# A change to a kernel

A Trainium2 kernel in Tile. Each change is traced through the code before it is run; then its result is given, and at the end why.

## The inputs

From the reference program:

~~~python
kernel_name = 'mk_adaln_d2_jaxref_r8_fb59f9'
~~~

The reference program's inputs, by name, type and shape:

~~~text
L0_attn_x: float32 [32, 256, 128]
L0_attn_w_dk: float32 [128, 128]
L0_attn_b_dk: float32 [128]
L0_attn_w_dv: float32 [128, 128]
L0_attn_b_dv: float32 [128]
L0_attn_w_uk: float32 [128, 128]
L0_attn_b_uk: float32 [128]
L0_attn_w_uv: float32 [128, 128]
L0_attn_b_uv: float32 [128]
L0_attn_w_o: float32 [128, 128]
L0_attn_b_o: float32 [128]
L0_ffn_gate_w: float32 [128, 8]
L0_ffn_w1: float32 [8, 128, 512]
L0_ffn_w2: float32 [8, 512, 128]
L0_ffn_w3: float32 [8, 128, 512]
L0_c: float32 [32, 128]
L0_wmod: float32 [128, 768]
L1_attn_in_proj_w: float32 [512, 128]
L1_attn_out_proj_w: float32 [128, 256]
L1_attn_conv_w_f: float32 [256, 4]
L1_attn_conv_b_f: float32 [256]
L1_attn_x_proj_w_f: float32 [40, 256]
L1_attn_dt_w_f: float32 [256, 8]
L1_attn_dt_b_f: float32 [256]
L1_attn_A_log_f: float32 [256, 16]
L1_attn_D_f: float32 [256]
L1_attn_conv_w_b: float32 [256, 4]
L1_attn_conv_b_b: float32 [256]
L1_attn_x_proj_w_b: float32 [40, 256]
L1_attn_dt_w_b: float32 [256, 8]
L1_attn_dt_b_b: float32 [256]
L1_attn_A_log_b: float32 [256, 16]
L1_attn_D_b: float32 [256]
L1_attn_ln1_g: float32 [128]
L1_attn_ln1_b: float32 [128]
L1_attn_ln_g: float32 [128]
L1_attn_ln_b: float32 [128]
L1_attn_kan_coef: float32 [2, 128, 128, 8]
L1_ffn_gate_w: float32 [128, 8]
L1_ffn_gate_b: float32 [8]
L1_ffn_w1: float32 [8, 128, 512]
L1_ffn_b1: float32 [8, 512]
L1_ffn_w2: float32 [8, 512, 128]
L1_ffn_b2: float32 [8, 128]
L1_c: float32 [32, 128]
L1_wmod: float32 [128, 768]
~~~

## The kernel

This version passes the check below. Parts that the changes do not touch are left out, as marked.

~~~python
import itertools
import math
from contextlib import ExitStack
import numpy as np
import concourse.bacc as bacc
import concourse.bass as bass
import concourse.tile as tile
from concourse import mybir
from concourse.bass_utils import run_bass_kernel_spmd
from concourse.masks import make_identity, make_upper_triangular
F32 = mybir.dt.float32
U32 = mybir.dt.uint32
AF = mybir.ActivationFunctionType
ALU = mybir.AluOpType
AX = mybir.AxisListType
PSUM = bass.MemoryType.PSUM
DRAM = bass.MemoryType.DRAM
P = 128
D = 128
T = 256
H = 16
DH = 8
HP = 32
E = 8
FF = 512
NF = FF // P
CAP = 80
LAST = 16
FIN_X, FIN_G, FIN_S = D, 2 * D, 3 * D
FIN = 3 * D + 1
CHUNKS = 7 * (4,) + (2, 2)
BR = 2 * P
WID = D + 2
WBUF = 3
ROW = 2 * FF + NF * D
DI = 256
NB = DI // P
# ... lines 38 to 44 left out
MOD = 6 * D
SA, CA, GA, SB, CB, GB = range(6)
ROUND = 12582912.0
BIG = 1.0e30
MANUAL = {mybir.EngineType.PE, mybir.EngineType.Activation, mybir.EngineType.DVE, mybir.EngineType.Pool}
TURN = 6.283185
COLS = {}
for _name, _n in (
    ("b_dk", 1), ("b_dv", 1),
# ... lines 54 to 59 left out
def body(ctx: ExitStack, tc: tile.TileContext, a: dict, out: bass.AP):
    nc = tc.nc
    n_b = a["x"].shape[0]
    n_t = n_b * T // P
    n_p = n_b // 2
    def pool(stack, name, bufs=1, space=None):
        return stack.enter_context(tc.tile_pool(name=name, bufs=bufs, **({"space": space} if space else {})))
# ... lines 67 to 69 left out
    ident = const.tile([P, P], F32, tag="ident", name="ident")
    make_identity(nc, ident)
    mhalf = const.tile([P, 4], F32, tag="mhalf", name="mhalf")
# ... lines 73 to 77 left out
    def col(name, i=0, n=1):
        at = COLS[name][0] + i
        return cols[:, at : at + n]
    iota_e = const.tile([P, E], F32, tag="iota_e", name="iota_e")
    nc.gpsimd.iota(iota_e[:], pattern=[[1, E]], base=0, channel_multiplier=0, allow_small_or_imprecise_dtypes=True)
    xs = []
# ... lines 84 to 88 left out
    mods = []
    with ExitStack() as st:
        mp = pool(st, "modp", 2)
        mps = pool(st, "modps", 2, PSUM)
        for layer in range(2):
            wmod = mp.tile([P, MOD], F32, tag="wmod", name="wmod")
            nc.sync.dma_start(wmod[:], a[f"wmod{layer}"])
            cT = mp.tile([P, n_b], F32, tag="cT", name="cT")
            nc.sync.dma_start(cT[:], a[f"cT{layer}"])
            sc = mp.tile([P, n_b], F32, tag="sc", name="sc")
            nc.scalar.activation(sc[:], cT[:], AF.Silu)
            mod = mp.tile([n_b, MOD], F32, tag="mod", name="mod")
            for half in range(2):
                ps = mps.tile([n_b, MOD // 2], F32, tag="ps", name="ps")
                cut = slice(half * MOD // 2, (half + 1) * MOD // 2)
                nc.tensor.matmul(ps[:], sc[:], wmod[:, cut], start=True, stop=True)
                nc.vector.tensor_copy(mod[:, cut], ps[:])
            for which in (CA, CB):
                cut = mod[:, which * D : (which + 1) * D]
                nc.vector.tensor_scalar(cut, cut, 1.0, None, ALU.add)
            for which in (GA, GB):
                cut = mod[:, which * D : (which + 1) * D]
                sign = mp.tile([n_b, D], F32, tag="sign", name="sign")
                nc.vector.tensor_scalar(sign[:], cut, 0.0, 2.0, ALU.is_ge, ALU.mult)
                nc.vector.tensor_scalar(sign[:], sign[:], -1.0, None, ALU.add)
                size = mp.tile([n_b, D], F32, tag="size", name="size")
                nc.scalar.activation(size[:], cut, AF.Abs)
                nc.vector.tensor_scalar(size[:], size[:], 0.25, None, ALU.max)
                nc.vector.tensor_tensor(cut, sign[:], size[:], ALU.mult)
# ... lines 118 to 136 stand in the diff
    def tiles(t, n):
        return t.rearrange("p (b t) d -> p b t d", b=n)
    def transposed(ps, src, n):
        for t in range(n):
            nc.tensor.transpose(ps[:, t * P : (t + 1) * P], src[:, t, :], ident[:])
    names, named = itertools.count(), ""
    def over_e(v, n):
        return v.unsqueeze(2).to_broadcast([P, n, E])
    def restart(prefix):
        nonlocal names, named
        names, named = itertools.count(), prefix
    def wide(pl, n=n_t):
        k = f"{named}w{next(names)}"
        return pl.tile([P, n, E], F32, tag=k, name=k)
    def thin(pl, n=n_t):
        k = f"{named}t{next(names)}"
        return pl.tile([P, n], F32, tag=k, name=k)
    def first_max(pl, v, n=n_t):
        m = thin(pl, n)
        nc.vector.tensor_reduce(m[:], v[:], AX.X, ALU.max)
        eq = wide(pl, n)
        nc.vector.tensor_tensor(eq[:], v[:], over_e(m[:], n), ALU.is_equal)
        at = wide(pl, n)
        nc.vector.tensor_scalar(at[:], eq[:], -float(E), float(E), ALU.mult, ALU.add)
        nc.vector.tensor_tensor(at[:], at[:], iota_e[:].unsqueeze(1).to_broadcast([P, n, E]), ALU.add)
        first = thin(pl, n)
        nc.vector.tensor_reduce(first[:], at[:], AX.X, ALU.min)
        nc.vector.tensor_tensor(eq[:], at[:], over_e(first[:], n), ALU.is_equal)
        return m, eq
    upper = const.tile([P, P], F32, tag="upper", name="upper")
# ... lines 167 to 175 stand in the diff
        nc.vector.tensor_copy(tots[:], ps[:].rearrange("p (t e) -> p e t", e=E))
        cont = pl.tile([P, E, n], F32, tag=f"cont{k}", name=f"cont{k}")
        nc.gpsimd.memset(cont[:], 1.0)
        nc.gpsimd.memset(cont[:, :, 0:1], 0.0)
        so_far = pl.tile([P, E, n], F32, tag=f"sofar{k}", name=f"sofar{k}")
        nc.vector.tensor_tensor_scan(
            so_far[:].rearrange("p e t -> p (e t)"),
            cont[:].rearrange("p e t -> p (e t)"),
            tots[:].rearrange("p e t -> p (e t)"),
            0.0,
            ALU.mult,
# ... lines 187 to 193 stand in the diff
    n_blocks = 2 * n_tok // BR + E - 1
    layer0 = ctx.enter_context(ExitStack())
    rc = pool(layer0, "r_const")
    rh = pool(layer0, "r_h")
    rt = pool(layer0, "r_t")
    rs = pool(layer0, "r_s", 2)
    gate0 = rc.tile([P, E], F32, tag="gate0", name="gate0")
# ... lines 201 to 205 left out
    blank = rc.tile([P, FILL, WID], F32, tag="blank", name="blank")
    nc.gpsimd.memset(blank[:], 0.0)
    nc.gpsimd.memset(blank[:, :, D : D + 1], float(4 * n_tok))
    def blanked(part, parts):
        n = room // P // FILL // parts
        flat = rows_in[0:room, :].rearrange("(p a k) w -> p a (k w)", p=P, k=FILL)
        ins = nc.scalar.dma_start(
            flat[:, part * n : (part + 1) * n, :],
            blank[:].rearrange("p k w -> p (k w)").unsqueeze(1).to_broadcast([P, n, FILL * WID]),
        )
        blanks.append(ins.ins.name)
        if part == 0:
            nc.scalar.dma_start(rows_in[room:, :].rearrange("(p k) w -> p k w", k=2), blank[:, 0:2, :])
    ids = rc.tile([P, n_t], F32, tag="ids", name="ids")
    nc.gpsimd.iota(ids[:], pattern=[[P, n_t]], base=0, channel_multiplier=1, allow_small_or_imprecise_dtypes=True)
    ids2 = rc.tile([P, n_t], F32, tag="ids2", name="ids2")
    nc.gpsimd.tensor_scalar(ids2[:], ids[:], float(n_tok), None, ALU.add)
    filled = rc.tile([P, E], F32, tag="filled", name="filled")
    nc.gpsimd.iota(
        filled[:], pattern=[[n_tok, E]], base=-1, channel_multiplier=0, allow_small_or_imprecise_dtypes=True
    )
    groups = {"in": [], "out": []}
    sync = mybir.DependencyInfo(mybir.DependencyClass.Sync, mybir.DependencyReason.DATA)
    blanks = []
    def scattered(group, **args):
        ins = nc.gpsimd.indirect_dma_start(in_offset=None, **args).ins
        tc.declare_no_dep(ins, group=group, reason="rows of their own")
        tc.add_to_no_dep_group(group, ins)
        for b in blanks if group == "in" else ():
            tc.add_manual_dep(ins, b, sync, reason="blank rows first")
        groups[group].append(ins.name)
# ... lines 237 to 243 stand in the diff
        lg = rt.tile([P, n, E], F32, tag=k + "lg", name="lg")
        for i in range(n // 4):
            p = first // 2 + i
            mod = rs.tile([P, 2, 2 * D], F32, tag="mod", name="mod")
# ... lines 248 to 265 stand in the diff
                )
            nc.vector.tensor_copy(lg[:, 4 * i : 4 * i + 4, :].rearrange("p t e -> p (t e)"), ps[:, : 4 * E])
            yield
        restart(k)
        mag = wide(rt, n)
        nc.scalar.activation(mag[:], lg[:], AF.Abs)
        def multiplier(to, m, base):
            far = wide(rt, n)
            nc.vector.tensor_tensor(far[:], mag[:], over_e(m[:], n), ALU.max)
            diff = wide(rt, n)
            nc.vector.tensor_tensor(diff[:], lg[:], over_e(m[:], n), ALU.subtract)
            nc.vector.scalar_tensor_tensor(far[:], far[:], 0.02, diff[:], ALU.mult, ALU.add)
            nc.vector.tensor_scalar(far[:], far[:], 0.0, None, ALU.is_ge)
            ex = wide(rt, n)
            nc.vector.tensor_tensor(ex[:], base[:], over_e(m[:], n), ALU.subtract)
            nc.scalar.activation(ex[:], ex[:], AF.Exp)
            nc.vector.tensor_tensor(ex[:], ex[:], far[:], ALU.mult)
            tot = thin(rt, n)
            nc.vector.tensor_reduce(tot[:], ex[:], AX.X, ALU.add)
            nc.vector.reciprocal(to, tot[:])
        of_t = slice(2 * first, 2 * first + n)
        for to, of in zip(hs, (ids, ids2)):
            nc.gpsimd.tensor_copy(to[:, :, D], of[:, of_t])
        m1, hot1 = first_max(rt, lg, n)
        yield
        multiplier(hs[0][:, :, D + 1], m1, lg)
        yield
        rest = wide(rt, n)
        nc.vector.tensor_scalar(rest[:], hot1[:], -BIG, None, ALU.mult)
        nc.vector.tensor_tensor(rest[:], rest[:], lg[:], ALU.add)
        m2, hot2 = first_max(rt, rest, n)
        yield
        multiplier(hs[1][:, :, D + 1], m2, rest)
# ... lines 299 to 305 stand in the diff
        nc.vector.tensor_tensor(
            at[:], before[:].rearrange("p e t -> p t e"), within.rearrange("p (t e) -> p t e", e=E), ALU.add
        )
        rows_at = []
        for i, hot_i in enumerate((hot1, hot2)):
            nc.vector.tensor_tensor(hot_i[:], hot_i[:], at[:], ALU.mult)
            row = thin(rt, n)
            nc.vector.tensor_reduce(row[:], hot_i[:], AX.X, ALU.add)
            row_u = rt.tile([P, n], U32, tag=f"{k}row{i}", name=f"{k}row{i}")
            nc.vector.tensor_copy(row_u[:], row[:])
            rows_at.append(row_u)
        yield
        for t in range(n):
            for row_u, h in zip(rows_at, hs):
# ... lines 320 to 324 left out
                )
            yield
    with ExitStack() as st:
# ... lines 328 to 496 stand in the diff
                )
# ... lines 498 to 533 stand in the diff
        op = pool(st, "b_op", 4)
        ps_m = pool(st, "b_psm", 2, PSUM)
        ps_h = pool(st, "b_psh", 2, PSUM)
        ps_o = pool(st, "b_pso", 2, PSUM)
# ... lines 538 to 541 left out
            iota_k[:], pattern=[[1, n_blocks]], base=0, channel_multiplier=0, allow_small_or_imprecise_dtypes=True
        )
        empty = bc.tile([P, E], F32, tag="empty", name="empty")
# ... lines 545 to 551 stand in the diff
        nc.vector.tensor_tensor(blocks[:], filled[:], empty[:], ALU.subtract)
        nc.vector.tensor_scalar(blocks[:], blocks[:], 1.0 / BR, 0.5 - 0.5 / BR, ALU.mult, ALU.add)
        nc.vector.tensor_scalar(blocks[:], blocks[:], ROUND, None, ALU.add)
# ... lines 555 to 558 left out
        nc.vector.tensor_tensor(
            past[:],
            iota_k[:].unsqueeze(2).to_broadcast([P, n_blocks, E]),
            upto[:].unsqueeze(1).to_broadcast([P, n_blocks, E]),
            ALU.is_ge,
        )
        of = thin(bc, n_blocks)
        nc.vector.tensor_reduce(of[:], past[:], AX.X, ALU.add)
        nc.vector.tensor_tensor(past[:], past[:], blocks[:].unsqueeze(1).to_broadcast([P, n_blocks, E]), ALU.mult)
        at = thin(bc, n_blocks)
        nc.vector.tensor_reduce(at[:], past[:], AX.X, ALU.add)
        nc.vector.tensor_tensor(at[:], iota_k[:], at[:], ALU.subtract)
        nc.vector.tensor_scalar(at[:], at[:], float(P), None, ALU.mult)
        nc.vector.scalar_tensor_tensor(at[:], of[:], float(n_tok // 2), at[:], ALU.mult, ALU.add)
# ... lines 573 to 587 left out
        for j in range(n_blocks):
# ... lines 589 to 610 left out
            hT = bp.tile([P, BR], F32, tag="hT", name="hT")
# ... lines 612 to 625 left out
            for t in range(2):
                for c in range(NF):
                    f = 2 * FF + c * D
                    nc.tensor.matmul(
# ... lines 630 to 634 left out
                        skip_group_check=True,
# ... lines 636 to 656 left out
    rt = pool(ctx, "d_rt")
    def choose(c, bank):
# ... lines 659 to 675 left out
        _, hot = first_max(rt, pr, n)
        flat_hot = hot[:].rearrange("p t e -> p (t e)")
        yield
        ps = bank()
# ... lines 680 to 696 left out
        before = rt.tile([P, n, E], F32, tag="before", name="before")
        nc.vector.tensor_tensor(before[:].rearrange("p t e -> p e t"), upto[:], tots[:], ALU.subtract)
        yield
        ps = bank()
        nc.tensor.matmul(ps[:, :P], flat_hot, upper[:], start=True, stop=False, skip_group_check=True)
        nc.tensor.matmul(
# ... lines 703 to 707 left out
            skip_group_check=True,
# ... lines 709 to 715 left out
    with ExitStack() as st:
        wc = pool(st, "wc")
        sp = pool(st, "c_sp", 2)
# ... lines 719 to 722 left out
        ps_y = pool(st, "c_psy", 1, PSUM)
        ps_m = pool(st, "c_psm", 1, PSUM)
        y_bank = ps_y.tile([P, 2, T], F32, tag="y", name="y")
        m_bank = ps_m.tile([P, 2, T], F32, tag="m", name="m")
        turns = iter(range(10**6))
# ... lines 728 to 765 left out
        for i in range(2 * NB):
# ... lines 767 to 772 left out
            nc.vector.tensor_scalar(skip[:, i, :], ident[:], col("D", i), None, ALU.mult)
        das = []
        for d in range(2):
            das.append([wc.tile([P, 2, 2, T], F32, tag=f"da{d}{i}", name=f"da{d}{i}") for i in range(3)])
# ... lines 777 to 783 left out
        nc.vector.tensor_scalar(turn[:, 0:1], col("ln_g"), 1.0 / (2 * math.pi), None, ALU.mult)
        nc.vector.tensor_scalar(turn[:, 1:2], col("ln_b"), 1.0 / (2 * math.pi), None, ALU.mult)
# ... lines 786 to 788 left out
        def half_bank():
            return m_bank[:, next(turns) % 2, :]
        def vector_of(mod, i):
# ... lines 792 to 817 stand in the diff
            of_two = sp.tile([P, 2, 2, D], F32, tag="of_two", name="of_two", bufs=1)
            for i in range(2):
                of_i = rows_out[i * n_tok + b * T : i * n_tok + (b + 1) * T, :]
                reads("out", nc.sync.dma_start(of_two[:, i], of_i.rearrange("(t p) d -> p t d", p=P)))
            gb = sp.tile([P, D], F32, tag="gb0", name="gb0", bufs=1)
            nc.sync.dma_start(gb[:], mods[0][b, GB * D : (GB + 1) * D].partition_broadcast(P))
            mod = sp.tile([P, 2 * D], F32, tag="mod_a", name="mod_a", bufs=1)
            nc.sync.dma_start(mod[:], mods[1][b, 0 : 2 * D].partition_broadcast(P))
            yield
            nc.gpsimd.tensor_tensor(of_two[:, 0], of_two[:, 0], of_two[:, 1], ALU.add)
            nc.gpsimd.tensor_tensor(of_two[:, 0], of_two[:, 0], vector_of(gb, 0), ALU.mult)
            yield
# ... lines 830 to 841 stand in the diff
            nc.scalar.activation(oT[:], ps[:], AF.Identity, scale=col("ln1_g"), bias=col("ln1_b"))
            yield
            sz = sp.tile([P, NB, T], F32, tag="sz", name="sz", bufs=3)
            for n in range(NB):
                ps = half_bank()
                at = DI + n * P
                nc.tensor.matmul(ps[:], in_w[:, at : at + P], oT[:], start=True, stop=True)
                nc.scalar.copy(sz[:, n, :], ps[:])
            yield
            xc = sp.tile([P, 2, NB, T], F32, tag="xc", name="xc")
            for d in range(2):
                for n in range(NB):
                    ps = half_bank()
                    for c in range(DC - 1, -1, -1):
                        s = DC - 1 - c
                        to = ps[:, s:T] if d == 0 else ps[:, 0 : T - s]
                        of = oT[:, 0 : T - s] if d == 0 else oT[:, s:T]
                        nc.tensor.matmul(
                            to, taps[:, d, n, c, :], of, start=(s == 0), stop=(c == 0), skip_group_check=True
# ... lines 861 to 867 left out
            for d in range(2):
                for i in range(2):
                    ps = half_bank()
                    for n in range(NB):
                        nc.tensor.matmul(
# ... lines 873 to 877 left out
                            skip_group_check=True,
# ... lines 879 to 882 left out
            for d in range(2):
                ps = half_bank()
                for n in range(NB):
                    nc.tensor.matmul(
# ... lines 887 to 891 left out
                        skip_group_check=True,
# ... lines 893 to 910 left out
            ready[b] = h, sz, xc, dt, u, bc
        FRONT = 25
        def back(b, h, ys):
            x = row_of(b)
            mod = sp.tile([P, 4 * D], F32, tag="mod_b", name="mod_b")
            nc.sync.dma_start(mod[:], mods[1][b, GA * D : (GB + 1) * D].partition_broadcast(P))
            ps = half_bank()
            for t in range(2):
                for i in range(2 * NB):
                    nc.tensor.matmul(
# ... lines 921 to 925 left out
                        skip_group_check=True,
                    )
# ... lines 928 to 934 stand in the diff
            nc.scalar.activation(w[:], ps[:], AF.Identity, scale=turn[:, 0:1], bias=turn[:, 1:2])
            yield
# ... lines 937 to 939 left out
            for cut in halves:
# ... lines 941 to 943 left out
                nc.scalar.activation(m[:, cut], r[:, cut], AF.Identity, bias=rounds[:, 0:1])
                nc.scalar.activation(m[:, cut], m[:, cut], AF.Identity, bias=rounds[:, 1:2])
                yield
                nc.gpsimd.tensor_tensor(r[:, cut], r[:, cut], m[:, cut], ALU.subtract)
# ... lines 948 to 950 left out
            for cut in halves:
                nc.scalar.activation(r[:, cut], r[:, cut], AF.Sin, scale=TURN)
                nc.scalar.activation(m[:, cut], m[:, cut], AF.Sin, scale=-TURN, bias=halfpi[:])
            yield
            for k in range(0, GRID, 2):
                ps = half_bank()
                for t in range(2):
                    for i in (k, k + 1):
                        for j, of in enumerate((m, r)):
                            nc.tensor.matmul(
                                ps[:, t * D : (t + 1) * D],
                                of[:, i, t * P : (t + 1) * P],
# ... lines 963 to 965 left out
                                skip_group_check=True,
# ... lines 967 to 969 left out
            nc.gpsimd.tensor_tensor(h[:], h[:], vector_of(mod, 0), ALU.mult)
            nc.gpsimd.tensor_tensor(x, x, h[:], ALU.add)
            to = slice(b * T, (b + 1) * T)
            fin = fin_d[to, :].rearrange("(t p) w -> p t w", p=P)
            ins = nc.sync.dma_start(out_rows[to, :].rearrange("(t p) d -> p t d", p=P), x)
            stored.append(ins.ins.name)
            nc.sync.dma_start(fin[:, :, FIN_X : FIN_X + D], x)
# ... lines 977 to 983 stand in the diff
            yield
            ps = half_bank()
            transposed(ps, h2, 2)
            h2T = one.tile([P, T], F32, tag="h2T", name="h2T")
            nc.scalar.copy(h2T[:], ps[:])
            yield
            ps = half_bank()
# ... lines 991 to 994 left out
            at = 2 * b % (2 * LAST)
            nc.vector.tensor_copy(lg[:, at : at + 2, :].rearrange("p t e -> p (t e)"), ps[:, : 2 * E])
            done = 2 * (b + 1)
            if done % LAST == 0 and done < n_t:
                yield
                yield from choose(done // LAST - 1, half_bank)
        UNITS = 2 * NB * 2 * 2
        PER_Y = UNITS // (2 * NB)
        n_u = n_b * UNITS
        class Unit:
            def __init__(self, k):
# ... lines 1006 to 1008 left out
                qs, rows = divmod(i % PER_Y, 2)
# ... lines 1010 to 1017 left out
        def spread_out(k_a, k_u):
            work = []
# ... lines 1020 to 1027 left out
            for i in range(4):
                for of in work:
                    to, lhs, rhs = of[i]
# ... lines 1031 to 1044 left out
        def scanned(k):
            e = live[k]
            step = 1 if e.d == 0 else -1
            e.hs = big.tile([P, 4, T], F32, tag="hs", name="hs")
# ... lines 1049 to 1060 left out
        def gathered(k):
            pair = [live.pop(k), live.pop(k + 1)]
            e = pair[0]
            y = sums[k // PER_Y] = y_bank[:, k // PER_Y % 2, :]
            if k % PER_Y == 0:
                nc.tensor.matmul(
# ... lines 1067 to 1071 left out
                    skip_group_check=True,
                )
            for i in range(4):
                for of in pair:
                    j, r, p, q = of.groups[i]
                    nc.tensor.matmul(
# ... lines 1078 to 1082 left out
                        skip_group_check=True,
                    )
        gated = {}
        streams = []
        def gate_y(i):
            b, at = divmod(i, 2 * NB)
# ... lines 1089 to 1094 left out
        with tc.manual_schedule(engines=MANUAL):
# ... lines 1096 to 1116 left out
    with ExitStack() as st:
        wd = pool(st, "wd")
        sp = pool(st, "d_sp", 4)
        ps_m = pool(st, "d_psm", 3, PSUM)
# ... lines 1121 to 1132 left out
        def a_bank():
            return ps_m.tile([P, 512], F32, tag="m", name="m")
        for _ in choose(n_t // LAST - 1, a_bank):
# ... lines 1136 to 1140 left out
        at = wd.tile([P, E], F32, tag="at", name="at")
# ... lines 1142 to 1157 left out
        for half in range(4):
# ... lines 1159 to 1174 left out
        for e in range(E):
            of = fin[:CAP, e, :]
# ... lines 1177 to 1204 left out
            for name in stored:
                tc.add_manual_dep(ins, name, sync, reason="behind the residual's rows")
def laid_out(v):
# ... lines 1208 to 1223 left out
    inv = (np.float32(1.0) / np.float32(10000.0) ** (np.arange(0, DH, 2, dtype=np.float32) / np.float32(DH))).astype(
# ... lines 1225 to 1297 left out
~~~

## The check

Each version is built for the chip and then run in the instruction-level simulator with its race detector on. The run must end, and the outputs must be finite and agree with the reference within bounds. A version can fail by a data race, a semaphore race, a deadlock, NaN or inf, wrong values, a read of memory that it has not written, or a refusal by the build. The simulator fills memory that was never written with NaN and refuses most reads of bytes that still belong to an earlier tile. Tile gives a tile its slot at its first write; tiles of one tag take their slots in the order in which the code first writes them, while other ready work may be reordered; a deadlock over slots is found when the kernel is built. The race detector takes semaphore waits and drains, with what follows from them, as order. Queue order serves between TensorE's matmuls and transposes, except in the row-tile case below; on another engine it does not order a compute instruction's write after an earlier compute instruction's read, whatever the distance. It also counts as data races, when nothing orders them, two engines on one PSUM bank and 32-partition quadrant, reads included; two matmuls from different row tiles of one tiling mode into one bank and quadrant; and two Pool instructions in which different Q7 cores both read or both write the same 16 partitions, the cores being counted from each operand's start partition. A wait on an engine's compute instruction covers its earlier compute instructions. Most reads of SBUF or PSUM bytes last written under another tensor's name are refused, padding included.

## Change 1, to the kernel above

~~~diff
--- before.py
+++ after.py
@@ -118,19 +118,6 @@
             mod_d = scratch.tile([n_b, MOD], F32, tag=f"mod{layer}", name=f"mod{layer}")
             nc.sync.dma_start(mod_d[:], mod[:])
             mods.append(mod_d)
-    def norm(sp, to, src, eps, n=4):
-        st6 = sp.tile([P, n, 6], F32, tag="st6", name="st6")
-        mv = sp.tile([P, n, 2], F32, tag="mv", name="mv")
-        for t in range(n):
-            nc.vector.bn_stats(st6[:, t, :], src[:, t, :])
-            nc.vector.bn_aggr(mv[:, t, :], st6[:, t, :])
-        rstd = sp.tile([P, n], F32, tag="rstd", name="rstd")
-        nc.vector.tensor_scalar(rstd[:], mv[:, :, 1], eps, None, ALU.add)
-        nc.gpsimd.tensor_tensor(rstd[:], rstd[:], mhalf[:, :n], ALU.pow)
-        for t in range(n):
-            nc.vector.tensor_scalar(
-                to[:, t, :], src[:, t, :], mv[:, t, 0:1], rstd[:, t : t + 1], ALU.subtract, ALU.mult
-            )
     def per_row(mod, which, n):
         v = mod[:, :, which * D : (which + 1) * D]
         return v.unsqueeze(2).to_broadcast([P, n, 2, D])
@@ -167,9 +154,9 @@
     make_upper_triangular(nc, upper[:])
     ones = const.tile([P, P], F32, tag="ones", name="ones")
     nc.gpsimd.memset(ones[:], 1.0)
-    def running(pl, ps_m, hot, n):
+    def running(pl, bank, hot, n):
         flat_hot = hot[:].rearrange("p t e -> p (t e)")
-        ps = ps_m.tile([P, 512], F32, tag="m", name="m")[:, : n * E]
+        ps = bank()[:, : n * E]
         nc.tensor.matmul(ps[:], ones[:], flat_hot, start=True, stop=True)
         k = f"{named}{next(names)}"
         tots = pl.tile([P, E, n], F32, tag=f"tots{k}", name=f"tots{k}")
@@ -187,7 +174,7 @@
             ALU.add,
         )
         nc.vector.tensor_tensor(tots[:], so_far[:], tots[:], ALU.subtract)
-        ps = ps_m.tile([P, 512], F32, tag="m", name="m")[:, : n * E]
+        ps = bank()[:, : n * E]
         nc.tensor.matmul(ps[:], upper[:], flat_hot, start=True, stop=True)
         return tots, so_far, ps
     n_tok = n_b * T
@@ -237,7 +224,28 @@
     def reads(group, ins):
         for name in groups[group]:
             tc.add_manual_dep(ins.ins, name, sync, reason="scattered rows")
-    def routed(first, n_rows, ps_m):
+    def normed(sp, to, src, eps, n=2):
+        st6 = sp.tile([P, n, 6], F32, tag=f"st6_{n}", name="st6", bufs=3)
+        mv = sp.tile([P, n, 2], F32, tag=f"mv_{n}", name="mv", bufs=3)
+        for t in range(n):
+            nc.vector.bn_stats(st6[:, t, :], src[:, t, :])
+        for t in range(n):
+            nc.vector.bn_aggr(mv[:, t, :], st6[:, t, :])
+        yield
+        rstd = sp.tile([P, n], F32, tag=f"rstd_{n}", name="rstd", bufs=3)
+        off = sp.tile([P, n], F32, tag=f"off_{n}", name="off", bufs=3)
+        nc.gpsimd.tensor_scalar(rstd[:], mv[:, :, 1], eps, None, ALU.add)
+        nc.gpsimd.tensor_tensor(rstd[:], rstd[:], mhalf[:, :n], ALU.pow)
+        nc.gpsimd.tensor_tensor(off[:], mv[:, :, 0], rstd[:], ALU.mult)
+        nc.gpsimd.tensor_scalar(off[:], off[:], -1.0, None, ALU.mult)
+        yield
+        for t in range(n):
+            nc.scalar.activation(
+                to[:, t, :], src[:, t, :], AF.Identity, scale=rstd[:, t : t + 1], bias=off[:, t : t + 1]
+            )
+            if t % 2 == 1:
+                yield
+    def routed(first, n_rows, bank):
         n = 2 * n_rows
         k = f"{n}_"
         hs = [rh.tile([P, n, WID], F32, tag=f"h{i}_{n}", name=f"h{i}_{n}") for i in range(2)]
@@ -248,18 +256,18 @@
             for j in range(2):
                 nc.sync.dma_start(mod[:, j, :], mods[0][2 * p + j, SB * D : (CB + 1) * D].partition_broadcast(P))
             h = hs[0][:, 4 * i : 4 * i + 4, 0:D]
-            norm(rs, h, xs[p], 1e-5)
-            yield
+            yield from normed(rs, h, xs[p], 1e-5, 4)
             nc.gpsimd.tensor_tensor(tiles(h, 2), tiles(h, 2), per_row(mod, CB - SB, 2), ALU.mult)
             nc.gpsimd.tensor_tensor(tiles(h, 2), tiles(h, 2), per_row(mod, 0, 2), ALU.add)
             yield
-            ps = ps_m.tile([P, 512], F32, tag="m", name="m")
-            transposed(ps, h, 4)
             hT = rs.tile([P, 512], F32, tag="hT", name="hT")
-            nc.scalar.copy(hT[:], ps[:])
-            nc.scalar.copy(hs[1][:, 4 * i : 4 * i + 4, 0:D], h)
-            yield
-            ps = ps_m.tile([P, 512], F32, tag="m", name="m")
+            for j in range(2):
+                ps = bank()
+                transposed(ps, h[:, 2 * j : 2 * j + 2, :], 2)
+                nc.scalar.copy(hT[:, j * T : (j + 1) * T], ps)
+                nc.scalar.copy(hs[1][:, 4 * i + 2 * j : 4 * i + 2 * j + 2, 0:D], h[:, 2 * j : 2 * j + 2, :])
+                yield
+            ps = bank()
             for t in range(4):
                 nc.tensor.matmul(
                     ps[:, t * E : (t + 1) * E], hT[:, t * P : (t + 1) * P], gate0[:], start=True, stop=True
@@ -299,7 +307,7 @@
         yield
         hot = wide(rt, n)
         nc.vector.tensor_tensor(hot[:], hot1[:], hot2[:], ALU.add)
-        before, so_far, within = running(rt, ps_m, hot, n)
+        before, so_far, within = running(rt, bank, hot, n)
         nc.vector.tensor_tensor(before[:], before[:], filled[:].unsqueeze(2).to_broadcast([P, E, n]), ALU.add)
         nc.vector.tensor_tensor(filled[:], filled[:], so_far[:, :, n - 1], ALU.add)
         at = wide(rt, n)
@@ -328,169 +336,194 @@
         wa = pool(st, "wa")
         pads = pool(st, "pads")
         sp = pool(st, "a_sp", 2)
-        ap1 = pool(st, "a_1", 1)
-        pp = pool(st, "a_p", 3)
-        ps_s = pool(st, "a_pss", 3, PSUM)
-        ps_m = pool(st, "a_psm", 2, PSUM)
-        wdk, wdv, wuk, wuv, wo = (wa.tile([P, D], F32, tag=n, name=n) for n in ("wdk", "wdv", "wuk", "wuv", "wo"))
-        for t, n in ((wdk, "w_dk"), (wdv, "w_dv"), (wuk, "w_uk"), (wuv, "w_uv"), (wo, "w_o")):
+        ps_e = pool(st, "a_pse", 1, PSUM)
+        ps_x = pool(st, "a_psx", 2, PSUM)
+        ps_y = pool(st, "a_psy", 1, PSUM)
+        ps_m = pool(st, "a_psm", 1, PSUM)
+        o_bank = ps_y.tile([P, 2, T], F32, tag="o", name="o")
+        m_bank = ps_m.tile([P, 2, T], F32, tag="m", name="m")
+        turns = itertools.count()
+        def half_bank():
+            return m_bank[:, next(turns) % 2, :]
+        wuk, wuv, wo = (wa.tile([P, D], F32, tag=n, name=n) for n in ("wuk", "wuv", "wo"))
+        downs = [wa.tile([P, D], F32, tag=n, name=n) for n in ("wdk", "wdv")]
+        for t, n in (*zip(downs, ("w_dk", "w_dv")), (wuk, "w_uk"), (wuv, "w_uv"), (wo, "w_o")):
             nc.sync.dma_start(t[:], a[n])
         rows = wa.tile([P, 3, D], F32, tag="rows", name="rows")
         nc.sync.dma_start(rows[:].rearrange("p a d -> p (a d)"), a["rows"].partition_broadcast(P))
-        cosT = wa.tile([P, 4, DH], F32, tag="cosT", name="cosT")
-        sinT = wa.tile([P, 4, DH], F32, tag="sinT", name="sinT")
-        nc.sync.dma_start(cosT[:], a["cos"])
-        nc.sync.dma_start(sinT[:], a["sin"])
-        padded = []
-        for i in range(2):
-            three = [pads.tile([P, 4, H, HP], F32, tag=f"{n}{i}", name=f"{n}{i}") for n in ("q", "k", "v")]
-            for t in three:
+        cosT = wa.tile([P, 2, DH], F32, tag="cosT", name="cosT")
+        sinT = wa.tile([P, 2, DH], F32, tag="sinT", name="sinT")
+        nc.sync.dma_start(cosT[:], a["cos"][:, 0:2])
+        nc.sync.dma_start(sinT[:], a["sin"][:, 0:2])
+        w_kv = wa.tile([P, 2, D], F32, tag="w_kv", name="w_kv")
+        for i, (down, up, bias) in enumerate(((downs[0], wuk, "b_dk"), (downs[1], wuv, "b_dv"))):
+            ps = half_bank()
+            nc.tensor.transpose(ps[:, :P], down[:], ident[:])
+            downT = wa.tile([P, P], F32, tag=f"downT{i}", name=f"downT{i}")
+            nc.vector.tensor_copy(downT[:], ps[:, :P])
+            ps = half_bank()
+            nc.tensor.matmul(ps[:, :D], downT[:], up[:], start=True, stop=True)
+            nc.vector.tensor_copy(w_kv[:, i, :], ps[:, :D])
+            ps = half_bank()
+            nc.tensor.matmul(ps[:, :D], col(bias).to_broadcast([P, P]), up[:], start=True, stop=True)
+            nc.vector.tensor_tensor(rows[:, i, :], rows[:, i, :], ps[:, :D], ALU.add)
+        padded = {}
+        for n, bufs in (("q", 4), ("k", 2), ("v", 4)):
+            padded[n] = [pads.tile([P, 2, H, HP], F32, tag=f"{n}{i}", name=f"{n}{i}") for i in range(bufs)]
+            for t in padded[n]:
                 nc.gpsimd.memset(t[:], 0.0)
-            for t in three[1:]:
-                nc.gpsimd.memset(t[:, :, :, DH : DH + 1], 1.0)
-            padded.append(three)
-        cosB = cosT[:].unsqueeze(2).to_broadcast([P, 4, H, DH])
+                if n != "q":
+                    nc.gpsimd.memset(t[:, :, :, DH : DH + 1], 1.0)
+        def pad(n, b):
+            return padded[n][b % len(padded[n])]
+        cosB = cosT[:].unsqueeze(2).to_broadcast([P, 2, H, DH])
         half = DH // 2
         def rope(to, src):
-            turned = ap1.tile([P, 4, H, DH], F32, tag="turned", name="turned")
+            turned = sp.tile([P, 2, H, DH], F32, tag="turned", name="turned")
             nc.gpsimd.tensor_tensor(to[:, :, :, 0:DH], src, cosB, ALU.mult)
             for lo, of in ((0, half), (half, 0)):
                 nc.gpsimd.tensor_tensor(
                     turned[:, :, :, lo : lo + half],
                     src[:, :, :, of : of + half],
-                    sinT[:, :, lo : lo + half].unsqueeze(2).to_broadcast([P, 4, H, half]),
+                    sinT[:, :, lo : lo + half].unsqueeze(2).to_broadcast([P, 2, H, half]),
                     ALU.mult,
                 )
             nc.gpsimd.tensor_tensor(to[:, :, :, 0:DH], to[:, :, :, 0:DH], turned[:], ALU.add)
-        def heads_transposed(to, pad, bb):
-            ps = ps_s.tile([P, 2, 2 * T], F32, tag="s", name="s")
+        def row_of(b):
+            return xs[b // 2][:, 2 * (b % 2) : 2 * (b % 2) + 2, :]
+        mod_of, kTs, qTs, qmTs = {}, {}, {}, {}
+        def prepared(b):
+            q_pad, k_pad, v_pad = (pad(n, b) for n in "qkv")
+            mod = mod_of[b] = sp.tile([P, 3 * D], F32, tag="mod", name="mod", bufs=5)
+            nc.sync.dma_start(mod[:], mods[0][b, 0 : 3 * D].partition_broadcast(P))
+            h = sp.tile([P, 2, D], F32, tag="h", name="h", bufs=3)
+            yield from normed(sp, h, row_of(b), 1e-5)
+            ca, sa = (mod[:, i * D : (i + 1) * D].unsqueeze(1).to_broadcast([P, 2, D]) for i in (CA, SA))
+            nc.gpsimd.tensor_tensor(h[:], h[:], ca, ALU.mult)
+            nc.gpsimd.tensor_tensor(h[:], h[:], sa, ALU.add)
+            nc.gpsimd.memset(q_pad[:, :, :, DH : DH + 1], 0.0)
+            yield
+            rope(q_pad, h[:].rearrange("p t (h d) -> p t h d", d=DH))
+            ps = half_bank()
+            transposed(ps, h, 2)
+            hT = sp.tile([P, T], F32, tag="hT", name="hT")
+            nc.scalar.copy(hT[:], ps)
+            yield
+            kk = sp.tile([P, 2, D], F32, tag="kk", name="kk")
+            for t in range(2):
+                ps = half_bank()
+                nc.tensor.matmul(
+                    ps,
+                    hT[:, t * P : (t + 1) * P],
+                    w_kv[:].rearrange("p i d -> p (i d)"),
+                    start=True,
+                    stop=True,
+                )
+                nc.vector.tensor_tensor(kk[:, t, :], ps[:, 0:D], rows[:, 0, :], ALU.add)
+                nc.vector.tensor_tensor(
+                    v_pad[:, t, :, 0:DH],
+                    ps[:, D:].rearrange("p (h d) -> p h d", d=DH),
+                    rows[:, 1, :].rearrange("p (h d) -> p h d", d=DH),
+                    ALU.add,
+                )
+                yield
+            rope(k_pad, kk[:].rearrange("p t (h d) -> p t h d", d=DH))
+        PREPARED = 8
+        def heads_transposed(to, of, g):
+            ps = half_bank()
+            for t in range(2):
+                src = of[:, t, 4 * g : 4 * g + 4, :]
+                nc.tensor.transpose(ps[:, t * P : (t + 1) * P], src.rearrange("p h d -> p (h d)"), ident[:])
+            nc.scalar.copy(to[:, g, :], ps)
+        def turned(b):
+            kT = kTs[b] = sp.tile([P, 4, T], F32, tag="kT", name="kT", bufs=3)
+            qT = qTs[b] = sp.tile([P, 4, T], F32, tag="qT", name="qT")
             for g in range(4):
-                for t in range(2):
-                    src = pad[:, 2 * bb + t, 4 * g : 4 * g + 4, :]
-                    at = (g % 2) * T + t * P
-                    nc.tensor.transpose(ps[:, g // 2, at : at + P], src.rearrange("p h d -> p (h d)"), ident[:])
-            nc.scalar.copy(to[:].rearrange("p g t -> p (g t)"), ps[:].rearrange("p i t -> p (i t)"))
-        def prepared(p):
-            q_pad, k_pad, v_pad = padded[p % 2]
-            mod = sp.tile([P, 2, 3 * D], F32, tag="mod", name="mod")
-            for i in range(2):
-                nc.sync.dma_start(mod[:, i, :], mods[0][2 * p + i, 0 : 3 * D].partition_broadcast(P))
-            h = sp.tile([P, 4, D], F32, tag="h", name="h")
-            norm(sp, h, xs[p], 1e-5)
-            nc.gpsimd.tensor_tensor(tiles(h, 2), tiles(h, 2), per_row(mod, CA, 2), ALU.mult)
-            nc.gpsimd.tensor_tensor(tiles(h, 2), tiles(h, 2), per_row(mod, SA, 2), ALU.add)
-            yield
-            ps = ps_m.tile([P, 512], F32, tag="m", name="m")
-            transposed(ps, h, 4)
-            hT = sp.tile([P, 512], F32, tag="hT", name="hT")
-            nc.scalar.copy(hT[:], ps[:])
-            nc.gpsimd.memset(q_pad[:, :, :, DH : DH + 1], 0.0)
-            rope(q_pad, h[:].rearrange("p t (h d) -> p t h d", d=DH))
-            yield
-            for wd, wu, bias, row, which in ((wdk, wuk, "b_dk", 0, "k"), (wdv, wuv, "b_dv", 1, "v")):
-                ps = ps_m.tile([P, 512], F32, tag="m", name="m")
-                nc.tensor.matmul(ps[:], wd[:], hT[:], start=True, stop=True)
-                cT = sp.tile([P, 512], F32, tag="ckvT", name="ckvT")
-                nc.scalar.activation(cT[:], ps[:], AF.Identity, bias=col(bias))
+                heads_transposed(kT, pad("k", b), g)
                 yield
-                ps = ps_m.tile([P, 512], F32, tag="m", name="m")
-                for t in range(4):
-                    nc.tensor.matmul(
-                        ps[:, t * D : (t + 1) * D], cT[:, t * P : (t + 1) * P], wu[:], start=True, stop=True
-                    )
-                up = ps[:].rearrange("p (t d) -> p t d", t=4)
-                over = rows[:, row, :].unsqueeze(1).to_broadcast([P, 4, D])
-                if which == "k":
-                    kk = ap1.tile([P, 4, D], F32, tag="kk", name="kk")
-                    nc.vector.tensor_tensor(kk[:], up, over, ALU.add)
-                    rope(k_pad, kk[:].rearrange("p t (h d) -> p t h d", d=DH))
-                else:
-                    nc.vector.tensor_tensor(
-                        v_pad[:, :, :, 0:DH],
-                        up.rearrange("p t (h d) -> p t h d", d=DH),
-                        over.rearrange("p t (h d) -> p t h d", d=DH),
-                        ALU.add,
-                    )
+                heads_transposed(qT, pad("q", b), g)
                 yield
-            ready[2 * p] = ready[2 * p + 1] = mod
-        def unit(jp, g, keys, queries):
-            sc = ps_s.tile([P, 2, 2, T], F32, tag="s", name="s")
+        UNITS_A = 8
+        n_s = n_b * UNITS_A
+        exs = {}
+        def unit(to, k, stationary, moving):
+            g, jp = divmod(k % UNITS_A, 2)
             for t in range(2):
                 for i in range(2):
                     r = slice(HP * (2 * jp + i), HP * (2 * jp + i + 1))
+                    yield to[:, i, t, :], stationary[r, g, t * P : (t + 1) * P], moving[r, g, :]
+        def scores(k_e, k_m):
+            work = []
+            if 0 <= k_e < n_s:
+                b = k_e // UNITS_A
+                e = exs[k_e] = ps_e.tile([P, 2, 2, T], F32, tag="e", name="e")
+                work.append(unit(e, k_e, kTs[b], qmTs[b]))
+            found = None
+            if 0 <= k_m < n_s:
+                b = k_m // UNITS_A
+                found = ps_x.tile([P, 2, 2, T], F32, tag="x", name="x")
+                work.append(unit(found, k_m, qTs[b], kTs[b]))
+            for pair in zip(*work):
+                for to, lhs, rhs in pair:
+                    nc.tensor.matmul(to, lhs, rhs, start=True, stop=True)
+            if 0 <= k_e < n_s:
+                ex = sp.tile([P, 2, 2, T], F32, tag="ex", name="ex", bufs=4)
+                nc.scalar.activation(ex[:], exs[k_e][:], AF.Exp, scale=1.0 / math.sqrt(DH))
+                exs[k_e] = ex
+            if found is not None:
+                b, i = divmod(k_m, UNITS_A)
+                nc.vector.tensor_reduce(
+                    pad("q", b)[:, :, 2 * i : 2 * i + 2, DH].rearrange("p t h -> p h t"),
+                    found[:],
+                    AX.X,
+                    ALU.max,
+                    negate=True,
+                )
+        oTs = {}
+        def weighted(k):
+            b, i = divmod(k, UNITS_A)
+            g = i // 2
+            if g == 0:
+                oTs[b] = sp.tile([P, 4, T], F32, tag="oT", name="oT")
+            pair = exs.pop(k), exs.pop(k + 1)
+            o = o_bank[:, k // 2 % 2, :]
+            for t in range(2):
+                for j in range(4):
                     nc.tensor.matmul(
-                        sc[:, i, t, :], keys[r, g, t * P : (t + 1) * P], queries[r, g, :], start=True, stop=True
+                        o[HP * j : HP * (j + 1), :],
+                        pad("v", b)[:, t, 4 * g + j, :],
+                        pair[j // 2][:, j % 2, t, :],
+                        start=(t == 0),
+                        stop=(t == 1),
+                        skip_group_check=True,
                     )
-            return sc
-        def maxima(b):
-            bb = b % 2
-            q_pad, k_pad, _ = padded[b // 2 % 2]
-            kT = sp.tile([P, 4, T], F32, tag="kT", name="kT")
-            heads_transposed(kT, k_pad, bb)
-            qT = sp.tile([P, 4, T], F32, tag="qT", name="qT")
-            heads_transposed(qT, q_pad, bb)
-            yield
-            for g in range(4):
-                for jp in range(2):
-                    sc = unit(jp, g, qT, kT)
-                    at = 4 * g + 2 * jp
-                    nc.vector.tensor_reduce(
-                        q_pad[:, 2 * bb : 2 * bb + 2, at : at + 2, DH].rearrange("p t h -> p h t"),
-                        sc[:],
-                        AX.X,
-                        ALU.max,
-                        negate=True,
+            nc.scalar.copy(oTs[b][:, g, :], o)
+        def finished(b):
+            oT = oTs.pop(b)
+            ao = sp.tile([P, 2, D], F32, tag="ao", name="ao")
+            for t in range(2):
+                for gg in range(2):
+                    ps = half_bank()
+                    for g in range(2):
+                        nc.tensor.transpose(
+                            ps[:, g * P : (g + 1) * P], oT[:, 2 * gg + g, t * P : (t + 1) * P], ident[:]
+                        )
+                    by_head = ps.rearrange("p (h d) -> p h d", d=HP)
+                    inv = sp.tile([P, H // 2], F32, tag="inv", name="inv")
+                    nc.vector.reciprocal(inv[:], by_head[:, :, DH])
+                    nc.vector.tensor_tensor(
+                        ao[:, t, gg * D // 2 : (gg + 1) * D // 2].rearrange("p (h d) -> p h d", d=DH),
+                        by_head[:, :, 0:DH],
+                        inv[:].unsqueeze(2).to_broadcast([P, H // 2, DH]),
+                        ALU.mult,
                     )
                     yield
-            qmT = sp.tile([P, 4, T], F32, tag="qmT", name="qmT")
-            heads_transposed(qmT, q_pad, bb)
-            scored[b] = kT, qmT
-            yield
-        def attended(b):
-            p, bb = divmod(b, 2)
-            kT, qmT = scored.pop(b)
-            v_pad = padded[p % 2][2]
-            x = xs[p][:, 2 * bb : 2 * bb + 2, :]
-            oT = sp.tile([P, 4, T], F32, tag="oT", name="oT")
-            for g in range(4):
-                exs = []
-                for jp in range(2):
-                    sc = unit(jp, g, kT, qmT)
-                    ex = pp.tile([P, 2, 2, T], F32, tag="ex", name="ex")
-                    nc.scalar.activation(ex[:], sc[:], AF.Exp, scale=1.0 / math.sqrt(DH))
-                    exs.append(ex)
-                    yield
-                av = ps_m.tile([P, 512], F32, tag="m", name="m")
-                for t in range(2):
-                    for j in range(4):
-                        nc.tensor.matmul(
-                            av[HP * j : HP * (j + 1), 0:T],
-                            v_pad[:, 2 * bb + t, 4 * g + j, :],
-                            exs[j // 2][:, j % 2, t, :],
-                            start=(t == 0),
-                            stop=(t == 1),
-                        )
-                nc.scalar.copy(oT[:, g, :], av[:, 0:T])
-            ao = sp.tile([P, 2, D], F32, tag="ao", name="ao")
-            for t in range(2):
-                ps = ps_m.tile([P, 512], F32, tag="m", name="m")
-                for g in range(4):
-                    nc.tensor.transpose(ps[:, g * P : (g + 1) * P], oT[:, g, t * P : (t + 1) * P], ident[:])
-                by_head = ps[:].rearrange("p (h d) -> p h d", d=HP)
-                inv = sp.tile([P, H], F32, tag="inv", name="inv")
-                nc.vector.reciprocal(inv[:], by_head[:, :, DH])
-                nc.vector.tensor_tensor(
-                    ao[:, t, :].rearrange("p (h d) -> p h d", d=DH),
-                    by_head[:, :, 0:DH],
-                    inv[:].unsqueeze(2).to_broadcast([P, H, DH]),
-                    ALU.mult,
-                )
-            yield
-            ps = ps_m.tile([P, 512], F32, tag="m", name="m")
+            ps = half_bank()
             transposed(ps, ao, 2)
             aoT = sp.tile([P, T], F32, tag="aoT", name="aoT")
-            nc.scalar.copy(aoT[:], ps[:, :T])
-            ps = ps_m.tile([P, 512], F32, tag="m", name="m")
+            nc.scalar.copy(aoT[:], ps)
+            yield
+            ps = half_bank()
             for t in range(2):
                 nc.tensor.matmul(
                     ps[:, t * D : (t + 1) * D], aoT[:, t * P : (t + 1) * P], wo[:], start=True, stop=True
@@ -498,36 +531,46 @@
             y = sp.tile([P, 2, D], F32, tag="y", name="y")
             nc.vector.tensor_tensor(
                 y[:],
-                ps[:, : 2 * D].rearrange("p (t d) -> p t d", t=2),
+                ps.rearrange("p (t d) -> p t d", t=2),
                 rows[:, 2, :].unsqueeze(1).to_broadcast([P, 2, D]),
                 ALU.add,
             )
-            ga = ready[b][:, bb, GA * D : (GA + 1) * D].unsqueeze(1).to_broadcast([P, 2, D])
+            yield
+            ga = mod_of.pop(b)[:, GA * D : (GA + 1) * D].unsqueeze(1).to_broadcast([P, 2, D])
             nc.gpsimd.tensor_tensor(y[:], y[:], ga, ALU.mult)
+            x = row_of(b)
             nc.gpsimd.tensor_tensor(x, x, y[:], ALU.add)
-        ready, scored = {}, {}
-        behind = []
-        def together(*work):
-            work = [w for w in work if w is not None]
-            while work:
-                work = [w for w in work if next(w, work) is not work]
+        starts = list(itertools.accumulate(CHUNKS, initial=0))
+        streams, behind = [], []
+        with tc.manual_schedule(engines=MANUAL):
+            for s in range(-2 * UNITS_A - PREPARED, n_s + 3 * UNITS_A):
+                b, i = divmod(s, UNITS_A)
+                scores(s + 1, s + UNITS_A)
+                if s % 2 == 1 and 0 <= s - 1 < n_s:
+                    weighted(s - 1)
+                m = s + UNITS_A - 2
+                if s % 2 == 0 and 0 <= m < n_s:
+                    b_m, g = m // UNITS_A, m % UNITS_A // 2
+                    if g == 0:
+                        qmTs[b_m] = sp.tile([P, 4, T], F32, tag="qmT", name="qmT")
+                    heads_transposed(qmTs[b_m], pad("q", b_m), g)
+                b_p, i_p = divmod(s + 2 * UNITS_A + PREPARED, UNITS_A)
+                if i_p == 0 and b_p < n_b:
+                    streams.append(prepared(b_p))
+                if i == 0 and 0 <= b + 2 < n_b:
+                    streams.append(turned(b + 2))
+                if i == 1 and 0 <= b - 1 < n_b:
+                    streams.append(finished(b - 1))
+                if i == 2 and b - 2 in range(4):
+                    blanked(b - 2, 4)
+                if i == 2 and b - 1 in starts[1:-1]:
+                    c = starts.index(b - 1) - 1
+                    behind.append(routed(starts[c], CHUNKS[c], half_bank))
+                streams[:] = [w for w in streams if next(w, w) is not w]
                 if behind and next(behind[0], behind) is behind:
                     behind.pop(0)
-        together(prepared(0))
-        ahead = None
-        together(maxima(0))
-        starts = list(itertools.accumulate(CHUNKS, initial=0))
-        for b in range(n_b):
-            if b in starts[1:]:
-                behind.append(routed(b - CHUNKS[starts.index(b) - 1], CHUNKS[starts.index(b) - 1], ps_m))
-            if b in range(1, 5):
-                blanked(b - 1, 4)
-            p, bb = divmod(b, 2)
-            if bb == 0:
-                ahead = prepared(p + 1) if p + 1 < n_p else None
-            together(attended(b), maxima(b + 1) if b + 1 < n_b else None, ahead if bb == 0 else None)
-        while behind:
-            together(behind.pop(0))
+                if s > n_s + UNITS_A + 1 and not streams and not behind:
+                    break
     with ExitStack() as st:
         bc = pool(st, "b_c")
         bp = pool(st, "b_bp", 3)
@@ -545,7 +588,7 @@
         nc.gpsimd.iota(
             empty[:], pattern=[[n_tok, E]], base=-1, channel_multiplier=0, allow_small_or_imprecise_dtypes=True
         )
-        for _ in routed(starts[-2], CHUNKS[-1], ps_m):
+        for _ in routed(starts[-2], CHUNKS[-1], lambda: ps_m.tile([P, 512], F32, tag="m", name="m")[:, :T]):
             pass
         restart("k")
         blocks = thin(bc, E)
@@ -792,26 +835,6 @@
             return mod[:, i * D : (i + 1) * D].unsqueeze(1).to_broadcast([P, 2, D])
         def row_of(b):
             return xs[b // 2][:, 2 * (b % 2) : 2 * (b % 2) + 2, :]
-        def normed(to, src, eps):
-            st6 = sp.tile([P, 2, 6], F32, tag="st6", name="st6", bufs=3)
-            mv = sp.tile([P, 2, 2], F32, tag="mv", name="mv", bufs=4)
-            for t in range(2):
-                nc.vector.bn_stats(st6[:, t, :], src[:, t, :])
-            for t in range(2):
-                nc.vector.bn_aggr(mv[:, t, :], st6[:, t, :])
-            yield
-            rstd = sp.tile([P, 2], F32, tag="rstd", name="rstd", bufs=4)
-            off = sp.tile([P, 2], F32, tag="off", name="off", bufs=4)
-            nc.gpsimd.tensor_scalar(rstd[:], mv[:, :, 1], eps, None, ALU.add)
-            nc.gpsimd.tensor_tensor(rstd[:], rstd[:], mhalf[:, :2], ALU.pow)
-            nc.gpsimd.tensor_tensor(off[:], mv[:, :, 0], rstd[:], ALU.mult)
-            nc.gpsimd.tensor_scalar(off[:], off[:], -1.0, None, ALU.mult)
-            yield
-            for t in range(2):
-                nc.scalar.activation(
-                    to[:, t, :], src[:, t, :], AF.Identity, scale=rstd[:, t : t + 1], bias=off[:, t : t + 1]
-                )
-            yield
         ready = {}
         def front(b):
             x = row_of(b)
@@ -830,12 +853,12 @@
             nc.gpsimd.tensor_tensor(x, x, of_two[:, 0], ALU.add)
             yield
             h = sp.tile([P, 2, D], F32, tag="h", name="h", bufs=4)
-            yield from normed(h, x, 1e-5)
+            yield from normed(sp, h, x, 1e-5)
             nc.gpsimd.tensor_tensor(h[:], h[:], vector_of(mod, CA), ALU.mult)
             nc.gpsimd.tensor_tensor(h[:], h[:], vector_of(mod, SA), ALU.add)
             yield
             o = one.tile([P, 2, D], F32, tag="o", name="o")
-            yield from normed(o, h, 1e-12)
+            yield from normed(sp, o, h, 1e-12)
             ps = half_bank()
             transposed(ps, o, 2)
             oT = one.tile([P, T], F32, tag="oT", name="oT")
@@ -928,7 +951,7 @@
             om = one.tile([P, 2, D], F32, tag="om", name="om")
             nc.scalar.copy(om[:].rearrange("p t d -> p (t d)"), ps[:])
             yield
-            yield from normed(om, om, 1e-12)
+            yield from normed(sp, om, om, 1e-12)
             ps = half_bank()
             transposed(ps, om, 2)
             w = one.tile([P, T], F32, tag="w", name="w")
@@ -977,7 +1000,7 @@
             nc.sync.dma_start(fin[:, :, FIN_G : FIN_G + D], vector_of(mod, GB - GA))
             yield
             h2 = one.tile([P, 2, D], F32, tag="h2", name="h2")
-            yield from normed(h2, x, 1e-5)
+            yield from normed(sp, h2, x, 1e-5)
             nc.gpsimd.tensor_tensor(h2[:], h2[:], vector_of(mod, CB - GA), ALU.mult)
             nc.gpsimd.tensor_tensor(h2[:], h2[:], vector_of(mod, SB - GA), ALU.add)
             nc.sync.dma_start(fin[:, :, 0:D], h2[:])
~~~

### Trace

1. Hunks in order.
 - `norm` is removed. It is replaced by the generator `normed(sp, to, src, eps, n)`, tags `st6_n`, `mv_n`, `rstd_n`, `off_n`, 3 slots each.
 - `running` and `routed` take `bank`, a callable giving a 256-column PSUM view.
 - `routed` transposes in two halves into `hT`.
 - Attention is rewritten. PSUM pools are `e` (1×2 banks), `x` (2×2 banks), `o_bank` and `m_bank` (1 each). There are new weights `w_kv`, per-batch pads q4/k2/v4, and a step loop over `s` under `manual_schedule`.
 - The last chunk's `routed` gets a lambda over `ps_m`.
 - Phase C's local `normed` is removed and its four calls pass `sp`.

2. PSUM space. `[P, 2, 2, T]` F32 is 4096 bytes, two banks. The total is 2 + 4 + 1 + 1 = 8 banks, which is exactly the 8 per partition.

3. Row tiles. Do two row tiles share a bank in `scores`? `unit` writes `to[:, i, t, :]` from rows `HP*(2*jp+i)`, so i=0 goes to one bank and i=1 to the other. For k_e = s+1 and k_m = s+8 the parities differ, so `jp` differs. Within one call the four row tiles go to four banks.

4. Accumulation flags. In `weighted`, output `o[HP * j : HP * (j + 1), :]` lies in quadrant j, with start at t=0 and stop at t=1. By the Trainium skill's PSUM page, `first_mm` clears bits over the bank in the written quadrants only. The four j groups lie in different quadrants, and the other half's group has already stopped. Uses of `m_bank` here are single matmuls with start and stop. No open group is cleared.

5. Halves of `m_bank`. Could a value be overwritten before it is read? Each `ps = half_bank()` is read before the next `yield`. `within` is read in the same stretch as `running`, which takes its two halves without yielding. Tile tracks accesses to the one tile, bank by bank.

6. Stage timing for batch b.
 - `prepared(b)` starts at s = 8b-24 and has stretches at 8b-24..8b-17; the last does `rope(k_pad, ...)`.
 - `turned(b)` runs 8b-16..8b-9.
 - Max scores run at s = 8b-8..8b-1.
 - The `qmT` transpose for g is at 8b+2g-6, one step after the maxima of g's second unit (8b+2g-7).
 - Exp scores for g are at 8b+2g-1 and 8b+2g.
 - `weighted` is at 8b+1, 3, 5, 7, and `finished` runs 8b+9..8b+15.
 Every producer precedes its consumer.

7. Slots under the manual order.
 - `mod` (5): written 8b-24, last read 8b+15; b+5 writes at 8b+16. Tight, but clear.
 - `kT` (3): 8b-16 to 8b+6; next at 8b+8.
 - `qT` (2): to 8b-1; next at 8b+1.
 - `qmT` (2): to 8b+6; next at 8b+10.
 - `ex` (4): three are live at once.
 - `oT` (2): to 8b+12; next at 8b+17.
 - v pad (4): read to 8b+7; rewritten 8b+13.
 - q pad: read to 8b; memset at 8b+11.
 - k pad (2): read to 8b-10; rewritten 8b-1.
 No cycle is found here.

8. Folded weights. `downT` as the stationary operand gives down @ up, and `col(bias).to_broadcast([P, P])` gives the bias row on every partition. The q column `DH` is memset to 0 before `turned`, so the maxima come from raw scores. The algebra holds.

9. Does the loop run long enough for `behind`? `CHUNKS` sums to 32, and the final call routes `starts[-2]` = 30, so n_b = 32 and n_s = 256. `range(-2 * UNITS_A - PREPARED, n_s + 3 * UNITS_A)` ends with s = 279. Each step calls `next` once on `behind[0]`.

10. Yields in `routed`.
 - Per group of four tiles: `normed` with n=4 gives 4 (after statistics, after `off`, at t=1, at t=3). One follows the modulation, two the transposes, one the gate. That is 8.
 - Then one each after the first `first_max`, the first `multiplier`, the second `first_max`, the second `multiplier`, and `rows_at`: 5.
 - The scatter loop's `yield` stands at the indentation of `for row_u, h in zip`, so it is one per t.
 - n=8: 16+5+8 = 29 yields, 30 calls to finish. n=4: 8+5+4 = 17 yields, 18 calls.

11. Starts. `if i == 2 and b - 1 in starts[1:-1]`: chunk c<7 enters at s = 8(4(c+1)+1)+2.
 - Chunk 0: 42..71. Chunk 1 enters at 74, so no backlog builds up.
 - Chunk 6 (b-1 = 28): 234..263, popped at 263.
 - Chunk 7 (b-1 = 30, rows 28 and 29) is appended at 250 but waits behind chunk 6. Its first call is at s = 264.

12. Calls left are 264..279, which is 16. Calls 1..13 reach the yield after `rows_at`. Calls 14, 15 and 16 scatter t = 0, 1, 2. Tile t = 3 would need call 17 at s = 280, outside the range. Could the break or anything later finish it? The break needs `not behind` and only shortens the loop. After it, only `routed(starts[-2], CHUNKS[-1], ...)` is run. The old `while behind: together(behind.pop(0))` is gone. Both scatters of chunk 7's last tile (the last 128 tokens of batch 29) are never issued.

13. Consequence. `filled` was already advanced, so the 128 tokens' slots in `rows_in` keep the blank rows, whose id is `float(4 * n_tok)`, beyond both id ranges. The scatter into `rows_out` goes by row id (its lines are left out), so nothing names those tokens' rows in `rows_out`. `front(29)` loads `of_two` from `rows_out[i * n_tok + b * T : ...]`, including those rows. No printed line fills `rows_out` beforehand; its declaration is left out. Unwritten memory holds NaN.

14. Remaining places. `blanked` runs at s = 18, 26, 34, 42, and the first scatters are at 42+13+8 = 63, so `blanks` is complete. In phase C `mv`, `rstd` and `off` drop from 4 slots to 3. Each is read one stretch after its write, but the stepping lines are left out, so a slot cycle there cannot be ruled in or out. The lambda for the last chunk yields 256 columns, enough for 4·E = 32.

15. Weighing. The lost scatter is certain on every schedule, since it is settled when the Python loop runs. The phase C slots are only a possibility. The build should accept the shortened program. The forecast is that NaN from the never-written rows of `rows_out` turns up downstream; a report as a never-written read is the near alternative, and finite wrong values would need `rows_out` to be pre-filled.

Verdict before the run: it produces NaN or inf (chance of passing: 7 in 100).

### Result

The version produced NaN or inf.

~~~text
NonfiniteError: rows_out_200 has 16384 nan elements, 50%
~~~

## Trying a fix

Steps 10 to 12 found it. The named `rows_out_200` has 16384 NaN elements, 128 rows of D = 128; that is 50% of the 32768 that one `of_i` read takes: tile t = 3 of `routed(28, 2, half_bank)`, whose scatter needs s = 280.

~~~diff
--- before.py
+++ after.py
@@ -544,5 +544,5 @@
         streams, behind = [], []
         with tc.manual_schedule(engines=MANUAL):
-            for s in range(-2 * UNITS_A - PREPARED, n_s + 3 * UNITS_A):
+            for s in range(-2 * UNITS_A - PREPARED, n_s + 4 * UNITS_A):
                 b, i = divmod(s, UNITS_A)
                 scores(s + 1, s + UNITS_A)
~~~

The range now ends at s = 287. Chunk 7 scatters its last tile at s = 280 and is popped at 281, where the existing break leaves the loop. The other work is guarded by `n_s`, `n_b` or chunk number, so the added steps issue only routing. No tile or bank is added. The failing run passed the build, which speaks against a slot deadlock over the phase C tags cut to 3 slots. A race or wrong value behind the NaN remains possible. Chance of passing: 89 in 100.

The patched version passed the check.

The run confirms that eight more steps of range let chunk 7 finish; the patched version was not run on a chip. The patch cures the fault: the missing scatters are now traced. It adds no order and gives up no part of the change. The bound is still a fixed margin that does not follow `CHUNKS`: after the last pop at s = 281 the range has six spare steps, 282 to 287, and no line asserts that `behind` is empty.

## Why change 1 failed

The rule comes from the code: an instruction that is not traced does not exist, so the schedule and the waits have nothing to order. Before the change the old `while behind: together(behind.pop(0))` drained the queue whatever the number of steps. The fixed range took over that duty without counting the backlog.

A chip would also lack those rows (not run); what it read there would be whatever the memory held.

The trace in hindsight. The forecast of NaN was right. Steps 9 to 12 decided it, and their counts hold. Step 15 is false in "turns up downstream": the message names `rows_out` itself, before the norm. Step 13 rested on left-out lines for the row-id scatter and the declaration of `rows_out`; the NaN bears out that nothing filled those rows. Step 14's doubt over three slots in phase C is settled: the patched version leaves `normed` alone, and it passed.

To carry over. When generators are stepped from a loop with a fixed range and no drain follows the loop, count the yields of the last queued generators, with the backlog of those ahead, against the steps that remain.
